# Prologue rebalancing: early hi/lo split of the conditioned activations, start-up credits for the output banks, and PE filler matmuls

A Trainium2 kernel in raw Bass, reviewed for correctness before it was run.

## The reference

~~~python
import numpy as np
import jax
import jax.numpy as jnp
def _softmax(x, axis=-1):
    return jax.nn.softmax(x, axis=axis)
def _gelu(x):
    return jax.nn.gelu(x, approximate=True)
def _silu(x):
    return jax.nn.silu(x)
def _sigmoid(x):
    return jax.nn.sigmoid(x)
def _layernorm(x, axis=-1, eps=1e-05):
    m = jnp.mean(x, axis=axis, keepdims=True)
    v = jnp.var(x, axis=axis, keepdims=True)
    return (x - m) / jnp.sqrt(v + eps)
def _scatter_add(tgt, idx, src, axis=0):
    return tgt.at[idx].add(src)
def _segment_sum(src, seg, n):
    return jax.ops.segment_sum(src, seg, n)
kernel_name = 'mk_adaln_ffn_d1_seqx_r8_f71a4a'
def setup_inputs(seed: int=0):
    np.random.seed(seed)
    _w = jnp.asarray
    def _rec_inputs():
        import jax
        import jax.numpy as jnp
        _rk = jax.random.key(seed)
        x = -8.015e-05 + 0.9999 * jax.random.normal(jax.random.fold_in(_rk, 1), (128, 32, 256), jnp.float32)
        _lenS = 32 - jax.random.randint(jax.random.fold_in(_rk, 7), (128,), 0, max(1, 32 // 4) + 1, jnp.int32)
        _lenS2 = 32 - jax.random.randint(jax.random.fold_in(_rk, 8), (128,), 0, max(1, 32 // 4) + 1, jnp.int32)
        cond_1024 = 0.00191187 + 0.999416 * jax.random.normal(jax.random.fold_in(_rk, 11), (128, 128), jnp.float32)
        return (x, cond_1024)
    x, cond_1024 = _rec_inputs()
    def _L0_cond_setup():
        import jax, jax.numpy as jnp
        import numpy as np
        B, N, V_DIM, Q_DIM = (32, 100, 256, 128)
        key = jax.random.key(seed)
        k1, k2, k3, k4 = jax.random.split(key, 4)
        v = jax.random.normal(k1, (B, N, V_DIM), dtype=jnp.float32)
        q = jax.random.normal(k2, (B, Q_DIM), dtype=jnp.float32)
        W3 = jax.random.normal(k3, (Q_DIM, V_DIM), dtype=jnp.float32) * (1.0 / np.sqrt(Q_DIM))
        b3 = jnp.zeros((V_DIM,), dtype=jnp.float32)
        W2 = jax.random.normal(k4, (V_DIM, V_DIM), dtype=jnp.float32) * (1.0 / np.sqrt(V_DIM))
        b2 = jnp.zeros((V_DIM,), dtype=jnp.float32)
        return {'v': v, 'q': q, 'W3': W3, 'b3': b3, 'W2': W2, 'b2': b2}
    _L0_cond_all = _L0_cond_setup()
    _L0_cond_in = {k: v for k, v in _L0_cond_all.items() if k in ('W3', 'b3', 'W2', 'b2')}
    del _L0_cond_all
    def _L0_ffn_setup():
        import jax, jax.numpy as jnp
        import numpy as np
        D_MODEL = 256
        HIDDEN = int(2 * D_MODEL * 4 / 3)
        def ternary_quant(w):
            s = jnp.mean(jnp.abs(w))
            q = jnp.clip(jnp.round(w / s), -1.0, 1.0) * s
            return w + jax.lax.stop_gradient(q - w)
        key = jax.random.key(seed)
        k0, k1, k2, k3 = jax.random.split(key, 4)
        x = jax.random.normal(k0, (4, 512, D_MODEL), dtype=jnp.float32)
        std_in = 1.0 / np.sqrt(D_MODEL)
        std_h = 1.0 / np.sqrt(HIDDEN)
        w1 = jax.random.uniform(k1, (HIDDEN, D_MODEL), jnp.float32, -std_in, std_in)
        w3 = jax.random.uniform(k2, (HIDDEN, D_MODEL), jnp.float32, -std_in, std_in)
        w2 = jax.random.uniform(k3, (D_MODEL, HIDDEN), jnp.float32, -std_h, std_h)
        return {'x': x, 'w1': w1, 'w3': w3, 'w2': w2}
    _L0_ffn_all = _L0_ffn_setup()
    _L0_ffn_in = {k: v for k, v in _L0_ffn_all.items() if k in ('w1', 'w3', 'w2')}
    del _L0_ffn_all
    return {'x': x, 'cond_1024': cond_1024, 'L0_cond_W3': _L0_cond_in['W3'], 'L0_cond_b3': _L0_cond_in['b3'], 'L0_cond_W2': _L0_cond_in['W2'], 'L0_cond_b2': _L0_cond_in['b2'], 'L0_ffn_w1': _L0_ffn_in['w1'], 'L0_ffn_w3': _L0_ffn_in['w3'], 'L0_ffn_w2': _L0_ffn_in['w2']}
def reference(x, cond_1024, L0_cond_W3, L0_cond_b3, L0_cond_W2, L0_cond_b2, L0_ffn_w1, L0_ffn_w3, L0_ffn_w2):
    import jax
    import jax.numpy as jnp
    def _L0_cond_ref(v, q, W3, b3, W2, b2):
        import jax, jax.numpy as jnp
        import numpy as np
        B, N, V_DIM, Q_DIM = (32, 100, 256, 128)
        q_emb = jax.nn.relu(q @ W3 + b3)
        n = v.shape[1]
        v_sum = jnp.sum(v, axis=1, keepdims=True)
        x = (n * v + v_sum) * q_emb[:, None, :]
        return jax.nn.relu(x @ W2 + b2)
    def _L0_ffn_ref(x, w1, w3, w2):
        import jax, jax.numpy as jnp
        import numpy as np
        D_MODEL = 256
        HIDDEN = int(2 * D_MODEL * 4 / 3)
        def ternary_quant(w):
            s = jnp.mean(jnp.abs(w))
            q = jnp.clip(jnp.round(w / s), -1.0, 1.0) * s
            return w + jax.lax.stop_gradient(q - w)
        w1q = ternary_quant(w1)
        w3q = ternary_quant(w3)
        w2q = ternary_quant(w2)
        h1 = jnp.einsum('bsd,hd->bsh', x, w1q)
        h3 = jnp.einsum('bsd,hd->bsh', x, w3q)
        g = jax.nn.silu(h1) * h3
        return jnp.einsum('bsh,dh->bsd', g, w2q)
    x = x + _L0_ffn_ref(_L0_cond_ref(x, cond_1024, L0_cond_W3, L0_cond_b3, L0_cond_W2, L0_cond_b2), L0_ffn_w1, L0_ffn_w3, L0_ffn_w2)
    return x
_drawn_inputs = setup_inputs
def setup_inputs(seed=0):
    import zlib
    import numpy as np
    out = dict(_drawn_inputs(seed))
    spreads = {'L0_cond_b3': (0.0, 0.1), 'L0_cond_b2': (0.0, 0.8)}
    factors = {}
    for name, (base, spread) in spreads.items():
        noise = np.random.default_rng([zlib.crc32(name.encode()), seed]).standard_normal(out[name].shape)
        drawn = base * np.exp(spread * noise) if base else spread * noise
        out[name] = jnp.asarray(drawn.astype(out[name].dtype))
    for name, factor in factors.items():
        out[name] = (out[name] * factor).astype(out[name].dtype)
    return out
~~~

## The kernel before

This version passed the check below.

~~~python
from contextlib import ExitStack
import concourse.bass as bass
from concourse import mybir
F32 = mybir.dt.float32
F32R = mybir.dt.float32r
BF16 = mybir.dt.bfloat16
ALU = mybir.AluOpType
ACT = mybir.ActivationFunctionType
AX = mybir.AxisListType
P = 128
WARM_UP = 5
BANK = 512
def adaln_ternary_ffn_kernel(nc, x, cond, W3, b3, W2, b2, w1, w3, w2, out):
    B, S, D = x.shape
    Q = cond.shape[1]
    H = w1.shape[0]
    DC = D // P
    HC = H // P
    HR = H - HC * P
    HR2 = 64
    RM = HR2 + HR
    W2_HALF = (HC + 1) // 2
    STEPS = HC + 1
    PARTS = [range(0, 2), range(2, STEPS)]
    LOADED = STEPS // 2
    GT = BANK
    NG = B * S // GT
    TT = GT // P
    HALVES = 2
    NH = NG * HALVES
    HT = GT // HALVES
    HB = HT // S
    HTT = TT // HALVES
    AHEAD = 2
    EARLY = AHEAD * HALVES
    SUMMED = 2
    NCT = 4
    SUM_AT = range(STEPS + 2, (NG - 1) * STEPS, STEPS)
    FIRST_OUT = 5
    TURNED = range(NG - 1)
    NC = 4
    BT = 32
    QB = P // BT
    HTB = HT // BT
    W_COUNT = float(H * D)
    assert B == P and Q == P and HR <= HR2 and RM <= P and NG == 8 and HT % S == 0 and DC == 2 and STEPS == 6 and EARLY == 4 and S == BT and len(SUM_AT) == NG - AHEAD
    x_v = x.rearrange("b s d -> (b s) d").rearrange("(g t p) d -> g p t d", t=TT, p=P)
    x_b = x.rearrange("b s d -> (b s) d").rearrange("(n b t) (c q e) -> n q t c b e", b=HTB, t=BT, c=DC, e=BT)
    out_b = out.rearrange("b s d -> (b s) d").rearrange("(g b t) (c q e) -> g q t c b e", b=GT // BT, t=BT, c=DC, e=BT)
    out_v = out.rearrange("b s d -> (b s) d").rearrange("(g t p) d -> g p t d", t=TT, p=P)
    with ExitStack() as ctx:
        def sb(name, shape, dt):
            return ctx.enter_context(nc.sbuf_tensor(name, shape, dt))
        def sem(name):
            return ctx.enter_context(nc.semaphore(name))
        cond_sb = sb("cond_sb", [P, Q], F32)
        b_rows = sb("b_rows", [2 * DC, P], F32)
        condT = sb("condT", [P, B], F32)
        b_cols = sb("b_cols", [P, 2 * DC], F32)
        b3_col = [b_cols[:, c:c + 1] for c in range(DC)]
        b2_col = [b_cols[:, DC + c:DC + c + 1] for c in range(DC)]
        W3_sb = sb("W3_sb", [P, D], F32)
        W2_sb = sb("W2_sb", [P, DC, D], F32)
        qT = sb("qT", [P, NH, DC, HB], F32)
        w1_sb = sb("w1_sb", [P, STEPS, D], F32)
        w3_sb = sb("w3_sb", [P, STEPS, D], F32)
        w2_sb = sb("w2_sb", [P, DC, H], F32)
        w1_t = sb("w1_t", [P, STEPS, D], BF16)
        w3_t = sb("w3_t", [P, STEPS, D], BF16)
        w2_t = sb("w2_t", [P, DC, H], BF16)
        abs_sums = sb("abs_sums", [P, 3, 2], F32)
        scales = sb("scales", [P, 3], F32)
        limits = sb("limits", [P, 3], F32)
        inverse = sb("inverse", [P, 3], F32)
        checked = sb("checked", [P, 3], F32)
        out_scale = sb("out_scale", [P, 1], F32)
        T13 = sb("T13", [P, DC, 2 * HC * P + 2 * HR2], F32R)
        T2 = sb("T2", [P, STEPS, D], F32R)
        ident = sb("ident", [P, P], F32)
        ident16 = sb("ident16", [P, P], BF16)
        ones = sb("ones", [P, P], F32)
        mix = sb("mix", [P, P], F32)
        blank = sb("blank", [P, P], BF16)
        warm = sb("warm", [P, 1], F32)
        xo = sb("xo", [P, AHEAD + 1, TT, D], F32)
        sizes = [sb(f"size{k}", [P, n], F32) for k, n in enumerate((STEPS * D, STEPS * D, DC * H))]
        xb = sb("xb", [P, NH, DC, HT], F32)
        turned = sb("turned", [P, 2, DC, GT], F32)
        xT = sb("xT", [P, 2, DC, HT], F32)
        vsum = sb("vsum", [P, 2, DC * HB], F32)
        y = sb("y", [P, 2, DC, HT], F32)
        x1 = sb("x1", [P, 2, DC, HT], F32)
        ct = sb("ct", [P, NCT, DC, HT], F32)
        c_hi = sb("c_hi", [P, NC, DC, GT], F32R)
        c_lo = sb("c_lo", [P, NC, DC, GT], F32R)
        silu = sb("silu", [P, 2, GT], F32)
        gf = sb("gf", [P, 3, GT], F32)
        g_hi = [sb(f"g_hi{j}", [P, GT], F32R) for j in range(HC)]
        g_lo = [sb(f"g_lo{j}", [P, GT], F32R) for j in range(HC)]
        g_rest = sb("g_rest", [P, GT], F32R)
        bank = ctx.enter_context(nc.psum_tensor("bank", [P, 8, BANK], F32))
        h1 = [bank[:, 2 * s, :] for s in range(2)]
        h3 = [bank[:, 2 * s + 1, :] for s in range(2)]
        o = [bank[:, 4 + b, :].rearrange("p (t d) -> p t d", t=2) for b in range(TT // 2)]
        o_turned = [bank[:, 4 + c, :] for c in range(DC)]
        o_last = bank[:, 6, 0:D]
        condT_ps = bank[:, 4, 0:B]
        b_cols_ps = bank[:, 3, 0:2 * DC]
        qT_ps = bank[:, 5, 0:DC * B].rearrange("p (c b) -> p c b", c=DC)
        sums_ps = [bank[:, b, 0:2] for b in (4, 5, 7)]
        w13_ps = [[bank[:, 2 + k + 2 * part, :].bitcast(BF16)[:, 0:DC * len(PARTS[part]) * P]
                   .rearrange("p (c n) -> p c n", c=DC) for part in range(2)] for k in range(2)]
        w2_ps = [bank[:, 4 + b, :].bitcast(BF16) for b in range(2)]
        def mixed_of(n):
            return bank[:, (6, 0, 2, 0)[n], :]
        def z_of(n):
            b = (7, 1, 7, 6)[n] if n < EARLY else (7, 6)[n % 2]
            return bank[:, b, :].rearrange("p (c n) -> p c n", c=DC)
        got_cond, got_W3, got_W2, got_b = sem("got_cond"), sem("got_W3"), sem("got_W2"), sem("got_b")
        got_w1, got_w3 = [[sem(f"got_w{k}_{part}") for part in range(2)] for k in (1, 3)]
        got_w2 = sem("got_w2")
        got_first = [sem(f"got_first{t}") for t in range(HTT)]
        got_half = [sem(f"got_half{n}") for n in range(1, EARLY)]
        got_blocks = [sem(f"got_blocks{n}") for n in range(NH)]
        got_group = sem("got_group")
        stored = sem("stored")
        turned_stored = [sem(f"turned_stored{s}") for s in range(2)]
        added = sem("added")
        const_ready = sem("const_ready")
        zeroed = sem("zeroed")
        blank_ready, mix_ready = sem("blank_ready"), sem("mix_ready")
        condT_done, condT_copied = sem("condT_done"), sem("condT_copied")
        b_cols_done, b_cols_copied = sem("b_cols_done"), sem("b_cols_copied")
        q_done, q_ready = sem("q_done"), sem("q_ready")
        abs_done, sums_done, limit_done = sem("abs_done"), sem("sums_done"), sem("limit_done")
        scale_step = sem("scale_step")
        first_abs_done = sem("first_abs_done")
        ternary_done = [sem(f"ternary_done{k}") for k in range(3)]
        checked_done = sem("checked_done")
        early_hi_done, early_lo_done = sem("early_hi_done"), sem("early_lo_done")
        wT_done = sem("wT_done")
        part_done = [sem("w1_part_done"), sem("w3_part_done")]
        T1_copied, T3_copied, T2_copied = sem("T1_copied"), sem("T3_copied"), sem("T2_copied")
        mixed_done, xT_done, vsum_done, y_done, x1_done = sem("mixed_done"), sem("xT_done"), sem("vsum_done"), sem("y_done"), sem("x1_done")
        z_done, relu_done, c_hi_done, c_lo_done = sem("z_done"), sem("relu_done"), sem("c_hi_done"), sem("c_lo_done")
        h1_done, h3_done = sem("h1_done"), sem("h3_done")
        silu_done, g_done, g_hi_done, g_lo_done = sem("silu_done"), sem("g_done"), sem("g_hi_done"), sem("g_lo_done")
        o_done = [sem(f"o_done{b}") for b in range(2)]
        o_free = [sem(f"o_free{b}") for b in range(2)]
        block = ctx.enter_context(nc.Block())
        def by_batch(ap):
            return ap.rearrange("p (b s) -> p b s", s=S)
        def flat(ap):
            return ap.rearrange("p c n -> p (c n)")
        def over_sequence(ap):
            return ap.unsqueeze(2).broadcast_to([P, DC * HB, S])
        def half_of(tensor, n):
            return tensor[:, n // HALVES % NC, :, n % HALVES * HT:(n % HALVES + 1) * HT]
        def kept(g):
            return xo[:, min(g, AHEAD)]
        def rows_of(j):
            return slice(0, P) if j < HC else slice(0, HR)
        def summed_at(m):
            return (SUM_AT.index(m) + AHEAD) * HALVES if m in SUM_AT else None
        @block.sync
        def _(sp):
            for free in o_free:
                sp.sem_inc(free, 1)
            def load_half(n):
                g, h = n // HALVES, n % HALVES
                sp.dma_start(kept(g)[:, h * HTT:(h + 1) * HTT], x_v[g, :, h * HTT:(h + 1) * HTT]).then_inc(got_half[n - 1], 16)
            def load_w13(w_sb, w, got):
                cut = LOADED * P
                sp.dma_start(w_sb[:, 0:LOADED, :], w[0:cut, :].rearrange("(j p) d -> p j d", p=P)).then_inc(got[0], 16)
                sp.dma_start(w_sb[:, LOADED:HC, :], w[cut:HC * P, :].rearrange("(j p) d -> p j d", p=P)).then_inc(got[1], 16)
                sp.dma_start(w_sb[0:HR, HC, :], w[HC * P:H, :]).then_inc(got[1], 16)
            for t in range(HTT):
                sp.dma_start(kept(0)[:, t], x_v[0, :, t]).then_inc(got_first[t], 16)
            load_half(1)
            sp.dma_start(W2_sb[:], W2.rearrange("(c p) n -> p c n", p=P)).then_inc(got_W2, 16)
            load_half(2)
            sp.wait_ge(zeroed, 2)
            load_w13(w1_sb, w1, got_w1)
            load_half(3)
            load_w13(w3_sb, w3, got_w3)
            sp.dma_start(w2_sb[:], w2.rearrange("(c p) h -> p c h", p=P)).then_inc(got_w2, 16)
            def load_blocks(n):
                for q in range(QB):
                    sp.dma_start(xb[q * BT:(q + 1) * BT, n].rearrange("t c (b e) -> t c b e", e=BT), x_b[n, q]
                                 ).then_inc(got_blocks[n], 16)
            for n in [*range(EARLY, EARLY + 3 * HALVES), *range(EARLY), *range(EARLY + 3 * HALVES, NH)]:
                load_blocks(n)
            sp.dma_start(kept(NG - 1), x_v[NG - 1]).then_inc(got_group, 16)
            for g in TURNED:
                sp.wait_ge(added, DC * (g + 1))
                for q in range(QB):
                    sp.dma_start(out_b[g, q], turned[q * BT:(q + 1) * BT, g % 2].rearrange("t c (b e) -> t c b e", e=BT)
                                 ).then_inc(turned_stored[g % 2], 16)
            for b, t0, t1, n in ((0, 0, 2, 1), (1, 2, 3, 1), (1, 3, 4, 2)):
                sp.wait_ge(o_free[b], NG + n)
                sp.dma_start(out_v[NG - 1, :, t0:t1], kept(NG - 1)[:, t0:t1]).then_inc(stored, 16)
            sp.wait_ge(stored, 16 * (TT // 2 + 1))
            for s in range(2):
                sp.wait_ge(turned_stored[s], 16 * QB * len(TURNED[s::2]))
        @block.gpsimd
        def _(pool):
            nc.gpsimd.memset(ident[:], 0.0).then_inc(const_ready, 1)
            pool.wait_ge(const_ready, 1)
            nc.gpsimd.affine_select(out=ident[:], in_=ident[:], compare_op=ALU.not_equal, fill=1.0, base=0,
                                    pattern=[[-1, P]], channel_multiplier=1).then_inc(const_ready, 1)
            nc.gpsimd.memset(w1_sb[:, HC, :], 0.0).then_inc(zeroed, 1)
            nc.gpsimd.memset(w3_sb[:, HC, :], 0.0).then_inc(zeroed, 1)
            pool.wait_ge(const_ready, 2)
            nc.gpsimd.tensor_copy(ident16[:], ident[:]).then_inc(const_ready, 1)
            nc.gpsimd.memset(ones[:], 1.0).then_inc(const_ready, 1)
            nc.gpsimd.memset(T2[:, HC, :].bitcast(F32), 0.0).then_inc(zeroed, 1)
            nc.gpsimd.memset(g_rest[:].bitcast(F32), 0.0).then_inc(zeroed, 1)
            def scale_by_q(n):
                pool.wait_ge(y_done, n - EARLY + 2)
                pool.wait_ge(z_done, n - 1)
                nc.gpsimd.tensor_tensor(by_batch(flat(x1[:, n % 2])), by_batch(flat(y[:, n % 2])),
                                        over_sequence(flat(qT[:, n])), ALU.mult).then_inc(x1_done, 1)
            def lo_of_c(n):
                pool.wait_ge(c_hi_done, n - EARLY + 1)
                nc.gpsimd.tensor_tensor(half_of(c_lo, n), ct[:, n % NCT], half_of(c_hi, n).bitcast(F32),
                                        ALU.subtract).then_inc(c_lo_done, 1)
            for n in range(EARLY):
                pool.wait_ge(early_hi_done, n + 1)
                nc.gpsimd.tensor_tensor(half_of(c_lo, n), ct[:, n % NCT], half_of(c_hi, n).bitcast(F32),
                                        ALU.subtract).then_inc(early_lo_done, 1)
            def add_x(g):
                for c in range(DC):
                    pool.wait_ge(o_free[c], g + 2)
                    for h in range(HALVES):
                        pool.wait_ge(got_blocks[g * HALVES + h], 16 * QB)
                    there = turned[:, g % 2, c].rearrange("p (h n) -> p h n", h=HALVES)
                    nc.gpsimd.tensor_tensor(there, there, xb[:, g * HALVES:(g + 1) * HALVES, c], ALU.add).then_inc(added, 1)
            for n in range(EARLY, NH, HALVES):
                for i in range(HALVES):
                    scale_by_q(n + i)
                if n // HALVES > AHEAD:
                    add_x(n // HALVES - AHEAD)
                for i in range(HALVES):
                    lo_of_c(n + i)
            add_x(TURNED[-1])
        @block.scalar
        def _(act):
            act.dma_start(cond_sb[:], cond).then_inc(got_cond, 16)
            act.dma_start(W3_sb[:], W3).then_inc(got_W3, 16)
            act.dma_start(b_rows[0:DC, :], b3.rearrange("(c p) -> c p", p=P)).then_inc(got_b, 16)
            act.dma_start(b_rows[DC:2 * DC, :], b2.rearrange("(c p) -> c p", p=P)).then_inc(got_b, 16)
            act.wait_ge(const_ready, 2)
            nc.scalar.activation(warm[:], ident[:, 0:1], ACT.Silu)
            act.wait_ge(condT_done, 1)
            nc.scalar.copy(condT[:], condT_ps).then_inc(condT_copied, 1)
            act.wait_ge(b_cols_copied, 1)
            act.wait_ge(q_done, DC)
            for c in range(DC):
                nc.scalar.activation(qT[:, :, c, :], qT_ps[:, c, :].rearrange("p (h b) -> p h b", b=HB), ACT.Relu,
                                     bias=b3_col[c]).then_inc(q_ready, 1)
            def relu(n):
                act.wait_ge(z_done, n + 1)
                if n >= NCT + EARLY:
                    act.wait_ge(c_lo_done, n - NCT - EARLY + 1)
                elif n >= NCT:
                    act.wait_ge(early_lo_done, n - NCT + 1)
                for c in range(DC):
                    nc.scalar.activation(ct[:, n % NCT, c, :], z_of(n)[:, c, :], ACT.Relu, bias=b2_col[c]
                                         ).then_inc(relu_done, 1)
            def hi_of_c(n):
                act.wait_ge(relu_done, DC * (n + 1))
                nc.scalar.copy(half_of(c_hi, n), ct[:, n % NCT]).then_inc(c_hi_done, 1)
            def abs_sum(k, w_sb, part, got, count):
                act.wait_ge(got, count)
                flat_w = w_sb[:].rearrange("p a b -> p (a b)")
                half = LOADED * D if k < 2 else H
                cols = slice(part * half, (part + 1) * half)
                nc.scalar.activation(sizes[k][:, cols], flat_w[:, cols], ACT.Abs,
                                     accum_out=abs_sums[:, k, part:part + 1]).then_inc(abs_done, 1)
            def signs_of_T13(k, part, copied):
                act.wait_ge(part_done[k], part + 1)
                first, whole = PARTS[part][0], len(PARTS[part]) - part
                nc.scalar.activation(T13[:, :, (k * HC + first) * P:(k * HC + first + whole) * P],
                                     w13_ps[k][part][:, :, 0:whole * P], ACT.Sign).then_inc(copied, 1)
                if part:
                    rest = 2 * HC * P + k * HR2
                    nc.scalar.activation(T13[:, :, rest:rest + HR2], w13_ps[k][part][:, :, whole * P:whole * P + HR2],
                                         ACT.Sign).then_inc(copied, 1)
            def signs_of_T2():
                act.wait_ge(wT_done, 1)
                act.wait_ge(zeroed, 4)
                nc.scalar.activation(T2[:, 0:W2_HALF, :],
                                     w2_ps[0][:, 0:W2_HALF * D].rearrange("p (j d) -> p j d", d=D), ACT.Sign
                                     ).then_inc(T2_copied, 1)
            def signs_of_T2_end():
                nc.scalar.activation(T2[:, W2_HALF:HC, :],
                                     w2_ps[1][:, 0:(HC - W2_HALF) * D].rearrange("p (j d) -> p j d", d=D), ACT.Sign
                                     ).then_inc(T2_copied, 1)
                for row in (0, HR2):
                    nc.scalar.activation(T2[row:row + HR, HC, :],
                                         w2_ps[1][0:HR, (HC - W2_HALF) * D:(STEPS - W2_HALF) * D], ACT.Sign
                                         ).then_inc(T2_copied, 1)
            relu(0)
            abs_sum(0, w1_sb, 0, got_w1[0], 16)
            abs_sum(0, w1_sb, 1, got_w1[1], 32)
            relu(1)
            abs_sum(1, w3_sb, 0, got_w3[0], 16)
            abs_sum(1, w3_sb, 1, got_w3[1], 32)
            signs_of_T13(0, 0, T1_copied)
            relu(2)
            signs_of_T13(1, 0, T3_copied)
            abs_sum(2, w2_sb, 1, got_w2, 16)
            def silu_step(m):
                j = m % STEPS
                r = rows_of(j)
                act.wait_ge(h1_done, m + 1)
                if m >= 2:
                    act.wait_ge(g_done, m - 1)
                nc.scalar.activation(silu[r, m % 2, :], h1[j % 2][r], ACT.Silu, scale=checked[r, 0:1]
                                     ).then_inc(silu_done, 1)
            def hi_step(m):
                j = m % STEPS
                act.wait_ge(g_done, m + 1)
                hi = g_hi[j][:] if j < HC else g_rest[0:HR, :]
                nc.scalar.copy(hi, gf[rows_of(j), m % 3, :]).then_inc(g_hi_done, 1)
            act.wait_ge(checked_done, 1)
            silu_step(0)
            relu(3)
            signs_of_T13(0, 1, T1_copied)
            signs_of_T13(1, 1, T3_copied)
            for m in range(NG * STEPS):
                n = summed_at(m)
                if n is not None:
                    hi_step(m)
                    for i in range(HALVES):
                        relu(n + i)
                        hi_of_c(n + i)
                if m + 1 < NG * STEPS:
                    silu_step(m + 1)
                if n is None:
                    hi_step(m)
                if m == 1:
                    signs_of_T2()
                if m == 2:
                    signs_of_T2_end()
        @block.tensor
        def _(pe):
            def mix_x(n):
                if n:
                    pe.wait_ge(got_half[n - 1], 16)
                if n == 3:
                    pe.wait_ge(x1_done, 2)
                if n == 2:
                    pe.wait_ge(b_cols_done, 1)
                mixed = mixed_of(n)
                for t in range(HTT):
                    if n == 0 and t == 1:
                        project_q()
                        transpose_b()
                    if n == 0:
                        pe.wait_ge(got_first[t], 16)
                    for c in range(DC):
                        there = mixed[:, c * HT + t * P:c * HT + (t + 1) * P]
                        rows = kept(n // HALVES)[:, n % HALVES * HTT + t, c * P:(c + 1) * P]
                        if n == SUMMED:
                            last = pe.transpose(there, rows, ident[:])
                        else:
                            last = pe.matmul(there, rows, mix[:], start=True, stop=True)
                last.then_inc(mixed_done, 1)
            def project_q():
                pe.wait_ge(got_W3, 16)
                pe.wait_ge(condT_copied, 1)
                for c in range(DC):
                    pe.matmul(qT_ps[:, c, :], W3_sb[:, c * P:(c + 1) * P], condT[:], start=True, stop=True
                              ).then_inc(q_done, 1)
            def transpose_b():
                pe.wait_ge(got_b, 16 * 2)
                pe.transpose(b_cols_ps, b_rows[:], ident[0:2 * DC, 0:2 * DC]).then_inc(b_cols_done, 1)
            def project_c(n):
                pe.wait_ge(x1_done, n + 1)
                if n >= EARLY:
                    pe.wait_ge(relu_done, DC * (n - n % HALVES))
                elif n == 2:
                    pe.wait_ge(relu_done, DC)
                z = z_of(n)
                for c in range(DC):
                    for k in range(DC):
                        last = pe.matmul(z[:, c, :], W2_sb[:, k, c * P:(c + 1) * P], x1[:, n % 2, k, :],
                                         start=(k == 0), stop=(k == DC - 1))
                last.then_inc(z_done, 1)
            def sum_partitions(k):
                if k == 2:
                    pe.wait_ge(first_abs_done, 1)
                pe.wait_ge(abs_done, (2, 4, 5)[k])
                pe.matmul(sums_ps[k], ones[:], abs_sums[:, k, :], start=True, stop=True).then_inc(sums_done, 1)
            def transpose_w13(k, part, w_t):
                pe.wait_ge(ternary_done[k], part + 1)
                for c in range(DC):
                    for i, j in enumerate(PARTS[part]):
                        last = pe.transpose(w13_ps[k][part][:, c, i * P:(i + 1) * P], w_t[:, j, c * P:(c + 1) * P],
                                            ident16[:])
                last.then_inc(part_done[k], 1)
            def transpose_w2():
                pe.wait_ge(ternary_done[2], 1)
                pe.wait_ge(T3_copied, 3)
                for j in range(STEPS):
                    rows = P if j < HC else HR
                    for c in range(DC):
                        col = (j % W2_HALF) * D + c * P
                        last = pe.transpose(w2_ps[j // W2_HALF][0:rows, col:col + P], w2_t[:, c, j * P:j * P + rows],
                                            ident16[:])
                last.then_inc(wT_done, 1)
            pe.wait_ge(blank_ready, 1)
            for _ in range(WARM_UP):
                pe.matmul(bank[:, 7, :], blank[:], blank[:].unsqueeze(1).broadcast_to([P, BANK // P, P]), start=True, stop=True)
            pe.wait_ge(const_ready, 2)
            pe.wait_ge(got_cond, 16)
            pe.transpose(condT_ps, cond_sb[:], ident[:]).then_inc(condT_done, 1)
            def keep_busy(n):
                for _ in range(n):
                    pe.matmul(bank[:, 7, 0:P], blank[:], blank[:], start=True, stop=True)
            keep_busy(2)
            pe.wait_ge(mix_ready, 6)
            mix_x(0)
            keep_busy(4)
            mix_x(1)
            keep_busy(2)
            pe.wait_ge(got_W2, 16)
            project_c(0)
            mix_x(2)
            project_c(1)
            mix_x(3)
            pe.wait_ge(const_ready, 4)
            sum_partitions(0)
            project_c(2)
            pe.wait_ge(x1_done, EARLY - 1)
            transpose_w13(0, 0, w1_t)
            pe.wait_ge(q_ready, DC)
            sum_partitions(1)
            project_c(3)
            transpose_w13(1, 0, w3_t)
            def hidden_product(m, dst, col, done):
                g, j = m // STEPS, m % STEPS
                w = P if j < HC else RM
                passes = [(k, part) for k in range(DC) for part in (c_hi, c_lo)]
                for i, (k, part) in enumerate(passes):
                    last = pe.matmul(dst[j % 2][0:w, :], T13[:, k, col:col + w], part[:, g % NC, k, :],
                                     start=(i == 0), stop=(i == len(passes) - 1))
                last.then_inc(done, 1)
            def h1_step(m):
                j = m % STEPS
                g = m // STEPS
                if j == 0 and g < AHEAD:
                    pe.wait_ge(early_lo_done, HALVES * (g + 1))
                elif j == 0:
                    pe.wait_ge(c_lo_done, HALVES * (g - AHEAD + 1))
                if m >= 2:
                    pe.wait_ge(g_done, m - 1)
                hidden_product(m, h1, (j if j < HC else 2 * HC) * P, h1_done)
            def h3_step(m):
                hidden_product(m, h3, (HC + m % STEPS) * P, h3_done)
            def output_share(m, b, tiles):
                g, j = m // STEPS, m % STEPS
                pe.wait_ge(g_lo_done, m + 1)
                parts = [(g_hi[j], P), (g_lo[j], P)] if j < HC else [(g_rest, RM)]
                if j == 0:
                    pe.wait_ge(o_free[b], g + 1)
                for i, (part, rows) in enumerate(parts):
                    for n, (t, out_ps) in enumerate(tiles.items()):
                        last = pe.matmul(out_ps, part[0:rows, t * P:(t + 1) * P], T2[0:rows, j, :],
                                         start=(j == 0 and i == 0 and n == 0), stop=(j == HC),
                                         skip_group_check=True)
                if j == HC:
                    last.then_inc(o_done[b], 1)
            def turned_step(m):
                g, j = m // STEPS, m % STEPS
                pe.wait_ge(g_lo_done, m + 1)
                parts = [(g_hi[j], P), (g_lo[j], P)] if j < HC else [(g_rest, RM)]
                if m == 0:
                    pe.wait_ge(T2_copied, 4)
                for c in range(DC):
                    if j == 0:
                        pe.wait_ge(o_free[c], g + 1)
                    for i, (part, rows) in enumerate(parts):
                        last = pe.matmul(o_turned[c], T2[0:rows, j, c * P:(c + 1) * P], part[0:rows, :],
                                         start=(j == 0 and i == 0), stop=(j == HC))
                    if j == HC:
                        last.then_inc(o_done[c], 1)
            def output_step(m):
                if m // STEPS in TURNED:
                    turned_step(m)
                    return
                for b in range(TT // 2):
                    output_share(m, b, {2 * b + t: o[b][:, t, :] for t in range(2)})
            pe.wait_ge(x1_done, EARLY)
            pe.wait_ge(T1_copied, 1)
            h1_step(0)
            pe.wait_ge(relu_done, DC * HALVES)
            pe.wait_ge(T3_copied, 1)
            h3_step(0)
            transpose_w13(0, 1, w1_t)
            h1_step(1)
            transpose_w13(1, 1, w3_t)
            pe.wait_ge(relu_done, DC * (EARLY - 1))
            sum_partitions(2)
            h3_step(1)
            LAST = (NG - 1) * STEPS
            for m in range(NG * STEPS):
                j = m % STEPS
                if m >= 2:
                    if m == 2:
                        pe.wait_ge(T1_copied, 3)
                    h1_step(m)
                    if m == 2:
                        pe.wait_ge(T3_copied, 3)
                    if j < HC:
                        h3_step(m)
                if m == 2:
                    transpose_w2()
                n = summed_at(m)
                if n is not None:
                    project_c(n)
                    project_c(n + 1)
                ready = m - 2
                if FIRST_OUT <= m < LAST + 2 and (ready % STEPS != 0 or n is not None):
                    if m == FIRST_OUT:
                        for late in range(ready):
                            output_step(late)
                    elif ready % STEPS == 1 and summed_at(m - 1) is None:
                        output_step(ready - 1)
                    output_step(ready)
            pe.wait_ge(relu_done, DC * NH)
            last_tiles = [(0, {0: o[0][:, 0, :], 1: o[0][:, 1, :]}), (1, {2: o[1][:, 0, :]}), (1, {3: o_last})]
            for j in range(STEPS - 3):
                for b, tiles in last_tiles:
                    output_share(LAST + j, b, tiles)
            for b, tiles in last_tiles:
                for j in range(STEPS - 3, STEPS):
                    output_share(LAST + j, b, tiles)
        @block.vector
        def _(dve):
            def scale_mixed(n):
                if n != SUMMED:
                    dve.wait_ge(mixed_done, n + 1)
                if n >= 2:
                    dve.wait_ge(z_done, n - 1)
                if n == SUMMED:
                    dve.wait_ge(y_done, 1)
                whole = flat(y[:, n % 2]) if n == SUMMED else mixed_of(n)
                nc.vector.tensor_tensor(by_batch(flat(x1[:, n % 2])), by_batch(whole),
                                        over_sequence(flat(qT[:, n])), ALU.mult).then_inc(x1_done, 1)
            def transpose_x(n):
                dve.wait_ge(got_blocks[n], 16 * QB)
                if n >= EARLY + 2:
                    dve.wait_ge(y_done, nth_summed(n - 2))
                nc.vector.transpose(flat(xT[:, n % 2]), flat(xb[:, n])).then_inc(xT_done, 1)
            def transposed(n):
                return mixed_of(n) if n == SUMMED else flat(xT[:, n % 2])
            def nth_summed(n):
                return 1 if n == SUMMED else n - EARLY + 2
            def sum_sequence(n):
                if n == SUMMED:
                    dve.wait_ge(mixed_done, n + 1)
                else:
                    dve.wait_ge(xT_done, n - EARLY + 1)
                nc.vector.tensor_reduce(vsum[:, n % 2, :], by_batch(transposed(n)), AX.X, ALU.add).then_inc(vsum_done, 1)
            def add_sum(n):
                dve.wait_ge(vsum_done, nth_summed(n))
                if n >= EARLY:
                    dve.wait_ge(x1_done, max(n - 1, SUMMED + 1))
                nc.vector.scalar_tensor_tensor(
                    out=by_batch(flat(y[:, n % 2])), in0=by_batch(transposed(n)), scalar=float(S),
                    in1=over_sequence(vsum[:, n % 2, :]), op0=ALU.mult, op1=ALU.add).then_inc(y_done, 1)
            def early_hi(n):
                dve.wait_ge(relu_done, DC * (n + 1))
                nc.vector.tensor_copy(half_of(c_hi, n), ct[:, n % NCT]).then_inc(early_hi_done, 1)
            def flat_weight(w):
                return w[:].rearrange("p a b -> p (a b)")
            def abs_sum(k, w_sb, n, got):
                dve.wait_ge(got, 16)
                nc.vector.scalar_tensor_tensor(out=sizes[k][:, 0:n], in0=flat_weight(w_sb)[:, 0:n], scalar=-1.0,
                                               in1=flat_weight(w_sb)[:, 0:n], op0=ALU.mult, op1=ALU.max,
                                               accum_out=abs_sums[:, k, 0:1]).then_inc(first_abs_done, 1)
            def limit(k):
                dve.wait_ge(sums_done, k + 1)
                nc.vector.tensor_scalar(limits[:, k:k + 1], sums_ps[k][:, 0:1], sums_ps[k][:, 1:2], 0.5 / W_COUNT,
                                        ALU.add, ALU.mult).then_inc(limit_done, 1)
            def above_limit(k, w_sb, w_t, cols):
                dve.wait_ge(limit_done, k + 1)
                nc.vector.scalar_tensor_tensor(out=flat_weight(w_t)[:, cols], in0=sizes[k][:, cols],
                                               scalar=limits[:, k:k + 1], in1=flat_weight(w_sb)[:, cols],
                                               op0=ALU.is_gt, op1=ALU.mult).then_inc(ternary_done[k], 1)
            def check_scales(cols, step):
                nc.vector.tensor_scalar(scales[:, cols], limits[:, cols], 2.0, None, ALU.mult).then_inc(scale_step, 1)
                dve.wait_ge(scale_step, step + 1)
                nc.vector.reciprocal(inverse[:, cols], scales[:, cols]).then_inc(scale_step, 1)
                dve.wait_ge(scale_step, step + 2)
                nc.vector.scalar_tensor_tensor(out=checked[:, cols], in0=inverse[:, cols], scalar=0.0,
                                               in1=scales[:, cols], op0=ALU.mult, op1=ALU.add
                                               ).then_inc(checked_done, 1)
            nc.vector.memset(blank[:], 0.0).then_inc(blank_ready, 1)
            nc.vector.memset(mix[:], 0.0).then_inc(mix_ready, 1)
            dve.wait_ge(mix_ready, 1)
            for i in range(P // S):
                nc.vector.memset(mix[i * S:(i + 1) * S, i * S:(i + 1) * S], 1.0).then_inc(mix_ready, 1)
            dve.wait_ge(const_ready, 2)
            dve.wait_ge(mix_ready, 5)
            nc.vector.scalar_tensor_tensor(out=mix[:], in0=ident[:], scalar=float(S), in1=mix[:], op0=ALU.mult,
                                           op1=ALU.add).then_inc(mix_ready, 1)
            dve.wait_ge(b_cols_done, 1)
            nc.vector.tensor_copy(b_cols[:], b_cols_ps).then_inc(b_cols_copied, 1)
            dve.wait_ge(q_ready, DC)
            parts = [slice(part[0] * D, (part[-1] + 1) * D) for part in PARTS]
            scale_mixed(0)
            scale_mixed(1)
            sum_sequence(SUMMED)
            add_sum(SUMMED)
            scale_mixed(SUMMED)
            early_hi(0)
            limit(0)
            above_limit(0, w1_sb, w1_t, parts[0])
            scale_mixed(3)
            early_hi(1)
            limit(1)
            above_limit(1, w3_sb, w3_t, parts[0])
            check_scales(slice(0, 1), 0)
            above_limit(0, w1_sb, w1_t, parts[1])
            abs_sum(2, w2_sb, H, got_w2)
            above_limit(1, w3_sb, w3_t, parts[1])
            early_hi(2)
            def g_step(m):
                g, j = m // STEPS, m % STEPS
                r = rows_of(j)
                dve.wait_ge(silu_done, m + 1)
                if m >= 3:
                    dve.wait_ge(g_lo_done, m - 2)
                if j < HC:
                    dve.wait_ge(h3_done, g * HC + j + 1)
                second = h3[j % 2] if j < HC else h1[j % 2][HR2:RM, :]
                if g == 0:
                    nc.vector.tensor_tensor(gf[r, m % 3, :], silu[r, m % 2, :], second, ALU.mult).then_inc(g_done, 1)
                else:
                    nc.vector.scalar_tensor_tensor(out=gf[r, m % 3, :], in0=second, scalar=out_scale[r], in1=silu[r, m % 2, :],
                                                   op0=ALU.mult, op1=ALU.mult).then_inc(g_done, 1)
            def lo_step(m):
                j = m % STEPS
                dve.wait_ge(g_hi_done, m + 1)
                hi = g_hi[j][:] if j < HC else g_rest[0:HR, :]
                lo = g_lo[j][:] if j < HC else g_rest[HR2:RM, :]
                nc.vector.tensor_tensor(lo, gf[rows_of(j), m % 3, :], hi.bitcast(F32), ALU.subtract
                                        ).then_inc(g_lo_done, 1)
            def residual(g, b, out_ps, t0, t1, done):
                dve.wait_ge(o_done[b], done)
                dve.wait_ge(got_group, 16)
                xg = kept(g)[:, t0:t1, :]
                nc.vector.tensor_tensor(xg, out_ps, xg, ALU.add).then_inc(o_free[b], 1)
            def scale_and_add_x(c):
                dve.wait_ge(o_free[c], 2)
                for n in range(HALVES):
                    dve.wait_ge(got_blocks[n], 16 * QB)
                there = turned[:, 0, c].rearrange("p (h n) -> p h n", h=HALVES)
                nc.vector.scalar_tensor_tensor(out=there, in0=there, scalar=out_scale[:, 0:1], in1=xb[:, 0:HALVES, c],
                                               op0=ALU.mult, op1=ALU.add).then_inc(added, 1)
            def turn(g, c):
                dve.wait_ge(o_done[c], g + 1)
                if g - 2 in TURNED:
                    dve.wait_ge(turned_stored[g % 2], 16 * QB * (g // 2))
                nc.vector.transpose(turned[:, g % 2, c], o_turned[c]).then_inc(o_free[c], 1)
            def due_in(steps, m):
                n = summed_at(m + steps)
                return n if n is not None and n > EARLY else EARLY if summed_at(m + steps - 1) == EARLY else None
            for m in range(NG * STEPS + 1):
                g, j = m // STEPS, m % STEPS
                if 0 < g < NG and j == 2:
                    for c in range(DC):
                        turn(g - 1, c)
                if m < NG * STEPS:
                    g_step(m)
                if m:
                    lo_step(m - 1)
                if m == 1:
                    early_hi(3)
                if m == 0:
                    limit(2)
                    above_limit(2, w2_sb, w2_t, slice(0, DC * H))
                if m == 5:
                    check_scales(slice(1, 3), 2)
                    dve.wait_ge(checked_done, 2)
                    nc.vector.tensor_tensor(out_scale[:], checked[:, 1:2], checked[:, 2:3], ALU.mult
                                            ).then_inc(scale_step, 1)
                    dve.wait_ge(scale_step, 5)
                if summed_at(m + 6) is not None:
                    transpose_x(summed_at(m + 6))
                n = due_in(6, m)
                if n is not None:
                    sum_sequence(n)
                n = due_in(5, m)
                if n is not None:
                    add_sum(n)
                n = due_in(4, m)
                if n is not None:
                    transpose_x(n + 1)
                n = due_in(3, m)
                if n is not None:
                    sum_sequence(n + 1)
                n = due_in(2, m)
                if n is not None:
                    add_sum(n + 1)
                if m == STEPS + 2:
                    for c in range(DC):
                        scale_and_add_x(c)
            residual(NG - 1, 0, o[0], 0, 2, NG)
            residual(NG - 1, 1, o[1][:, 0:1, :], 2, 3, NG)
            residual(NG - 1, 1, o_last.unsqueeze(1), 3, 4, NG + 1)
_INS = ["x", "cond_1024", "L0_cond_W3", "L0_cond_b3", "L0_cond_W2", "L0_cond_b2", "L0_ffn_w1", "L0_ffn_w3", "L0_ffn_w2"]
_OUTS = [((128, 32, 256), "float32")]
def kernel(**inputs):
    import numpy as _np
    import concourse.bacc as _bacc
    from concourse import mybir as _mybir
    from concourse.bass_utils import run_bass_kernel_spmd as _run
    nc = _bacc.Bacc("TRN2", target_bir_lowering=False, num_devices=1)
    arrays, args = {}, []
    for name in _INS:
        a = _np.ascontiguousarray(inputs[name])
        arrays[f"in_{name}_dram"] = a
        args.append(nc.dram_tensor(f"in_{name}_dram", a.shape, _mybir.dt.from_np(a.dtype), kind="ExternalInput").ap())
    for i, (shape, dtype) in enumerate(_OUTS):
        dt = _mybir.dt.from_np(_np.dtype(dtype))
        args.append(nc.dram_tensor(f"out_{i}_dram", shape, dt, kind="ExternalOutput").ap())
    adaln_ternary_ffn_kernel(nc, *args)
    r = _run(nc, [arrays], core_ids=[0])
    return r.results[0]["out_0_dram"]
~~~

## The change

The change shortens the start of the kernel. The rounded high halves of the first two activation halves move from the Vector engine, which is busy with the ternary weights, to GpSimd, which already computes the matching low halves. The sync queue issues its first loads before it hands out the initial `o_free` credits, and the PE runs fewer filler matmuls before `project_c(0)`.

~~~diff
--- before.py
+++ after.py
@@ -136,9 +136,9 @@
         scale_step = sem("scale_step")
         first_abs_done = sem("first_abs_done")
         ternary_done = [sem(f"ternary_done{k}") for k in range(3)]
         checked_done = sem("checked_done")
-        early_hi_done, early_lo_done = sem("early_hi_done"), sem("early_lo_done")
+        first_hi_done, early_hi_done, early_lo_done = sem("first_hi_done"), sem("early_hi_done"), sem("early_lo_done")
         wT_done = sem("wT_done")
         part_done = [sem("w1_part_done"), sem("w3_part_done")]
         T1_copied, T3_copied, T2_copied = sem("T1_copied"), sem("T3_copied"), sem("T2_copied")
         mixed_done, xT_done, vsum_done, y_done, x1_done = sem("mixed_done"), sem("xT_done"), sem("vsum_done"), sem("y_done"), sem("x1_done")
@@ -163,10 +163,8 @@
         def summed_at(m):
             return (SUM_AT.index(m) + AHEAD) * HALVES if m in SUM_AT else None
         @block.sync
         def _(sp):
-            for free in o_free:
-                sp.sem_inc(free, 1)
             def load_half(n):
                 g, h = n // HALVES, n % HALVES
                 sp.dma_start(kept(g)[:, h * HTT:(h + 1) * HTT], x_v[g, :, h * HTT:(h + 1) * HTT]).then_inc(got_half[n - 1], 16)
             def load_w13(w_sb, w, got):
@@ -178,8 +176,10 @@
                 sp.dma_start(kept(0)[:, t], x_v[0, :, t]).then_inc(got_first[t], 16)
             load_half(1)
             sp.dma_start(W2_sb[:], W2.rearrange("(c p) n -> p c n", p=P)).then_inc(got_W2, 16)
             load_half(2)
+            for free in o_free:
+                sp.sem_inc(free, 1)
             sp.wait_ge(zeroed, 2)
             load_w13(w1_sb, w1, got_w1)
             load_half(3)
             load_w13(w3_sb, w3, got_w3)
@@ -224,9 +224,14 @@
                 pool.wait_ge(c_hi_done, n - EARLY + 1)
                 nc.gpsimd.tensor_tensor(half_of(c_lo, n), ct[:, n % NCT], half_of(c_hi, n).bitcast(F32),
                                         ALU.subtract).then_inc(c_lo_done, 1)
             for n in range(EARLY):
-                pool.wait_ge(early_hi_done, n + 1)
+                if n < HALVES:
+                    pool.wait_ge(relu_done, DC * (n + 1))
+                    nc.gpsimd.tensor_copy(half_of(c_hi, n), ct[:, n % NCT]).then_inc(first_hi_done, 1)
+                    pool.wait_ge(first_hi_done, n + 1)
+                else:
+                    pool.wait_ge(early_hi_done, n - HALVES + 1)
                 nc.gpsimd.tensor_tensor(half_of(c_lo, n), ct[:, n % NCT], half_of(c_hi, n).bitcast(F32),
                                         ALU.subtract).then_inc(early_lo_done, 1)
             def add_x(g):
                 for c in range(DC):
@@ -421,11 +426,10 @@
                     pe.matmul(bank[:, 7, 0:P], blank[:], blank[:], start=True, stop=True)
             keep_busy(2)
             pe.wait_ge(mix_ready, 6)
             mix_x(0)
-            keep_busy(4)
+            keep_busy(2)
             mix_x(1)
-            keep_busy(2)
             pe.wait_ge(got_W2, 16)
             project_c(0)
             mix_x(2)
             project_c(1)
@@ -615,13 +619,11 @@
             scale_mixed(1)
             sum_sequence(SUMMED)
             add_sum(SUMMED)
             scale_mixed(SUMMED)
-            early_hi(0)
             limit(0)
             above_limit(0, w1_sb, w1_t, parts[0])
             scale_mixed(3)
-            early_hi(1)
             limit(1)
             above_limit(1, w3_sb, w3_t, parts[0])
             check_scales(slice(0, 1), 0)
             above_limit(0, w1_sb, w1_t, parts[1])
~~~

## The check

The check is the build for the chip, then a run in the instruction-level simulator with its race detector on. The run must end, and the outputs must be finite and agree with the reference within bounds. The ways it can end:

A. it passes
B. a data race: two accesses to the same memory (SBUF, PSUM or DRAM) that nothing orders, a PSUM bank conflict among them
C. a semaphore race: a wait that different increments can meet, or an increment or clear that is not ordered with a wait and can change what the wait sees
D. deadlock or hang: instructions wait on each other for ever, whether the build finds the cycle, the simulator stops, or the run times out
E. NaN or inf turns up in an output or on the way
F. wrong values: finite, but they differ from the reference by more than the check allows
G. a read of memory that was never written or still holds another tile's data, or an access out of bounds
H. the build refuses the kernel: no space, an operand or instruction that the hardware rules do not allow, or a check of the builder such as low-precision accumulation
I. the chip stops the program with an error

## The review, before the run

**GpSimd copy, then subtract (the riskiest edit).** For n = 0 and 1 the pool now writes `half_of(c_hi, n)` and reads it back at once.
- The Trainium skill's GPSIMD Engine Reference says consecutive Pool instructions are no barrier between the Q7 cores. The code puts `pool.wait_ge(first_hi_done, n + 1)` between the copy and the subtract.
- Only the pool increments `first_hi_done`, once per trip, so waits for 1 and 2 match exactly.

**Input of the copy.** `ct[:, n]` is written by `relu(n)` in two ACT instructions, each incrementing `relu_done`. The pool waits for `DC * (n + 1)`, which is 2 and then 4. Only ACT increments `relu_done`, in order, so no other increment can satisfy these waits.

**Renumbered waits.** The DVE now increments `early_hi_done` twice, at `early_hi(2)` and at `early_hi(3)` in trip m == 1. The pool waits for `n - HALVES + 1`, which is 1 for n = 2 and 2 for n = 3. No other engine waits on this semaphore.

**Readers of `c_hi` and `c_lo`.** `h1_step(0)` waits for `early_lo_done` ≥ 2. That covers lo(0) and lo(1), each behind its own high copy on the pool. Group 1 waits for 4, which also covers the DVE copies through `early_hi_done`. Four `early_lo_done` increments remain.

**Reuse of `ct` and `c_hi`.** `relu(4)` overwrites `ct[:, 0]` after `early_lo_done` ≥ 1, which now covers both pool reads of that slot. `c_hi` slot 0 is rewritten only for group 4, long after the PE consumed group 0. `relu(8)` also waits on `c_lo_done`, which the pool increments after its early work.

**Ordering the DVE lost.** The removed `early_hi(0)` and `early_hi(1)` made the DVE wait for `relu_done` 2 and 4. Nothing later on the DVE needs that:
- `scale_mixed(3)` has its own `mixed_done` ≥ 4 and `z_done` ≥ 2.
- `limit(0)` and `limit(1)` wait on `sums_done`.
- `above_limit` waits on `limit_done`.

**PSUM reuse.** The PE waits still stand.
- `project_c(2)` into bank 7 waits for `relu_done` ≥ 2.
- `h3_step(0)` into bank 1 waits for 4.
- `sum_partitions(2)` into bank 7 waits for 6.
- The part-1 weight transposes into banks 4 and 5 wait for `ternary_done` ≥ 2, which follows the DVE reads of the sums there.

**Filler matmuls.** `keep_busy` writes only bank 7 columns 0:128, and nobody reads that result. `project_c(0)` starts fresh groups in bank 7 on the same engine. The mixed products of `mix_x(0)` and `mix_x(1)` use banks 6 and 0. Removing filler changes only timing.

**`o_free` credits.** The two `sem_inc` calls now follow the first SP loads but precede `sp.wait_ge(zeroed, 2)`. No SP wait stands in front of them, so they cannot be blocked. The PE first needs a credit at m == 5. The DVE's first `turn(0, c)` follows `o_done`, which follows the PE's wait for that credit, so totals and order are unchanged.

**Deadlock.** The pool's first new wait needs only `relu(0)`: PE `project_c(0)`, then ACT. The pool's `const_ready` up to 4 and `zeroed` up to 4 are issued before the loop. `relu(1)` follows the `w1` loads, which need `zeroed` ≥ 2, already given. The DVE reaches `early_hi(2)` through `limit`, `above_limit` and `abs_sum`, none of which needs the pool loop. `h1_step(0)` then needs only the first two pool trips.

**Build and numerics.** Shapes are `[P, DC, HT]` on both sides, as in the DVE copy. The operands are in SBUF. The pool already writes F32R through `tensor_tensor` and already casts through `tensor_copy` into `ident16`. One extra semaphore stays within the 256 on the core, of which some are reserved.

**Least trusted place.** This is the GpSimd `tensor_copy` from F32 to F32R. If it did not round as the DVE's does, `c_lo` would become zero and the two-pass product would lose its low bits for group 0. The subtraction uses whatever was stored, so any genuine rounding is compensated. The F32R output path on this engine is already exercised by `c_lo`.

Chances: A 93%, B 2%, C 1%, D 1%, E 0.3%, F 1%, G 0.4%, H 1%, I 0.3%.

Forecast: A

## The result

The version passed the check. It also gave the right result on a Trainium2 chip.

## An earlier try

An earlier version of this change failed with a semaphore race:

~~~text
SemaphoreRace: DVE (I-1604) increments semaphore 154:early_hi_done from 2 to 3 and is not ordered after Pool (I-194)'s wait for it >= 1, which can be met by Pool (I-192) (incremented it to 1) and also by this update: on hardware the wait may pass after either.
~~~

From that version to this one:

~~~diff
--- before.py
+++ after.py
@@ -137,7 +137,7 @@
         first_abs_done = sem("first_abs_done")
         ternary_done = [sem(f"ternary_done{k}") for k in range(3)]
         checked_done = sem("checked_done")
-        early_hi_done, early_lo_done = sem("early_hi_done"), sem("early_lo_done")
+        first_hi_done, early_hi_done, early_lo_done = sem("first_hi_done"), sem("early_hi_done"), sem("early_lo_done")
         wT_done = sem("wT_done")
         part_done = [sem("w1_part_done"), sem("w3_part_done")]
         T1_copied, T3_copied, T2_copied = sem("T1_copied"), sem("T3_copied"), sem("T2_copied")
@@ -164,8 +164,6 @@
             return (SUM_AT.index(m) + AHEAD) * HALVES if m in SUM_AT else None
         @block.sync
         def _(sp):
-            for free in o_free:
-                sp.sem_inc(free, 1)
             def load_half(n):
                 g, h = n // HALVES, n % HALVES
                 sp.dma_start(kept(g)[:, h * HTT:(h + 1) * HTT], x_v[g, :, h * HTT:(h + 1) * HTT]).then_inc(got_half[n - 1], 16)
@@ -179,6 +177,8 @@
             load_half(1)
             sp.dma_start(W2_sb[:], W2.rearrange("(c p) n -> p c n", p=P)).then_inc(got_W2, 16)
             load_half(2)
+            for free in o_free:
+                sp.sem_inc(free, 1)
             sp.wait_ge(zeroed, 2)
             load_w13(w1_sb, w1, got_w1)
             load_half(3)
@@ -227,8 +227,10 @@
             for n in range(EARLY):
                 if n < HALVES:
                     pool.wait_ge(relu_done, DC * (n + 1))
-                    nc.gpsimd.tensor_copy(half_of(c_hi, n), ct[:, n % NCT]).then_inc(early_hi_done, 1)
-                pool.wait_ge(early_hi_done, n + 1)
+                    nc.gpsimd.tensor_copy(half_of(c_hi, n), ct[:, n % NCT]).then_inc(first_hi_done, 1)
+                    pool.wait_ge(first_hi_done, n + 1)
+                else:
+                    pool.wait_ge(early_hi_done, n - HALVES + 1)
                 nc.gpsimd.tensor_tensor(half_of(c_lo, n), ct[:, n % NCT], half_of(c_hi, n).bitcast(F32),
                                         ALU.subtract).then_inc(early_lo_done, 1)
             def add_x(g):
~~~

## Which parts matter

Each of these was run through the same check:

- the change without its part at lines 167 to 168 (from `for free in o_free:`) of the kernel before: failed with a data race ("PsumBankConflict: PSUM bank conflict (core 0): PE WRITE(bank) and the earlier DVE READ(bank) both use PSUM bank 4, partitions 0-31, and nothing orders them: the earlier instruction is DVE instruction #54 and engine PE is only synchronized with DVE instructions through #53. Two engines may not access one 2048-byte PSUM bank within the same 32-partition quadrant at the same time, reads included and whether or not their bytes overlap (here partitions 0-127 on DVE and 0-127 on PE): the bank is one single-ported RAM per partition and the hardware does not arb")
- the change without its part at lines 228 to 228 (from `pool.wait_ge(early_hi_done, n + 1)`) of the kernel before: read memory that it had not written, or went out of bounds ("RuntimeError: Attempt to read data for sbuf tensor c_hi (id: 44) accessed memory that's uninitialized")

## Why

**One semaphore, one incrementing engine.** Halves 0 and 1 of `c_hi` are now written by GpSimd, halves 2 and 3 still by the Vector engine. The passing version counts them apart: the pool copy has `.then_inc(first_hi_done, 1)`, and `early_hi(2)` and `early_hi(3)` increment `early_hi_done`. Pool waits are 1 and 2 on `first_hi_done`, then `n - HALVES + 1`, which is 1 and 2, on `early_hi_done`. Each value can be reached by one increment only.

The earlier try decides this point. There the pool copy also incremented `early_hi_done`, and every trip waited for `n + 1`. The wait for 1 belongs to trip n = 0. The tool reports it "can be met by Pool (I-192) (incremented it to 1) and also by this update". The update is the Vector engine's, from 2 to 3. The pool gives two increments, so this is the Vector engine's first, from `early_hi(2)`.

That instruction waits for `relu_done` ≥ 6 and the pool's copy for 2. Nothing makes the former follow the pool's wait. The simulated run counted in the harmless order and was still refused, because the order was not enforced.

**The pool must produce what it reads.** In trip n < `HALVES`, `pool.wait_ge(relu_done, DC * (n + 1))` orders the copy after both ACT instructions of `relu(n)`. `pool.wait_ge(first_hi_done, n + 1)` orders the subtract after the copy.

With the part at line 228 left out, the pool copy is missing while `early_hi(0)` and `early_hi(1)` are still gone from the Vector engine. The old wait for 1 is then met by `early_hi(2)`, which writes another half. The run stopped with "Attempt to read data for sbuf tensor c_hi (id: 44) accessed memory that's uninitialized". The transfer of work is therefore one edit: the Vector copies may go only because the pool copies came.

**Exactly one starting credit per output bank.** `sp.sem_inc(free, 1)` moved behind the first loads. Leaving out the deletion at lines 167 to 168 keeps the old loop beside the new one, so each `o_free` starts with two credits. Group 1 on the PE waits for `o_free[c]` ≥ 2, which is then met whether or not `turn(0, c)` has read the bank. The run reported a conflict on bank 4, which is `o_turned[0]`.

The instruction number fits. Counting Vector instructions without waits, 25 come before the loop. Trips m = 0 to 7 add 3, 3, 3, 3, 3, 7, 3 and 3, which makes 53. Number 54 is `turn(0, 0)` at m == 8.

With one credit, the value 2 needs the increment of `turn(0, c)` itself. That increment follows `o_done`, which follows the PE's wait for the first credit. The later place delays nothing needed: it stands before `sp.wait_ge(zeroed, 2)`, and the PE first needs a credit at m == 5.

**Readers further on.** `h1_step(0)` waits for `early_lo_done` ≥ 2 and group 1 for 4, so the PE sees both parts whichever engine wrote the high half.

**Not settled.** No run leaves out only the `first_hi_done` wait, so whether the check or the chip needs it is open (not run). The fewer `keep_busy` matmuls were not tried apart (not run); by the code nobody reads their result. No timing is shown, so whether the start became shorter is open. The runs with a part left out show that the credit must not be doubled, not that its new position matters.

## On a chip

A simulator pass alone leaves open whether GpSimd's `tensor_copy` from F32 to F32R stores on silicon what the simulator assumes, and whether the real Q7 cores respect the copy-then-subtract order. The second rests on the Trainium skill's GPSIMD Engine Reference, by which the completion that a semaphore wait sees means that the writes have landed in SBUF, and on the `first_hi_done` wait. That page's rule about reading partitions that another core wrote does not by itself ask for this wait: the copy and the subtract cover the same partitions, so each core reads back its own. The first point rests only on the code. The run on a Trainium2 chip gave the right result, which shows that neither spoiled the output of that run; it does not show which bits the copy stored, nor prove the absence of rare timings.

## The review in hindsight

The forecast was right. The deciding step was the count per semaphore: "Only the pool increments `first_hi_done`, once per trip" together with "The DVE now increments `early_hi_done` twice". That is the very property the earlier try lacked and failed on.

The review also closed the write-before-read chain for halves 0 and 1, which the run without line 228 shows to be necessary. For `o_free` it said "totals and order are unchanged", and this is correct, but it gave the total without showing its edge. It did not say that a second credit would let group 1 pass `o_free[c]` ≥ 2 before `turn(0, c)` had read bank 4. The run with the old loop kept shows that this count carries the PSUM reuse.

The place it trusted least, the F32R copy on GpSimd, proved harmless in the simulator and on the chip.

## What to carry to other kernels

When part of a counted series moves to another engine, give the moved part its own semaphore and renumber the waits of the rest. Two engines that increment one semaphore in no enforced order make a race with a wait that either's increment can meet, even if the simulated run counts correctly. When starting credits are moved, check that they are given exactly once: one credit too many can let the producer overwrite a PSUM bank that is still being read. When a write is deleted on one engine, find its replacement before the first reader.
